# Moving the residual subtraction for the recomputed first-convolution input from the vector engine to GpSimd

A Trainium2 kernel in raw Bass, reviewed for correctness before it was run.

## The reference

~~~python
import numpy as np
import jax
import jax.numpy as jnp
def _softmax(x, axis=-1):
    return jax.nn.softmax(x, axis=axis)
def _gelu(x):
    return jax.nn.gelu(x, approximate=True)
def _silu(x):
    return jax.nn.silu(x)
def _sigmoid(x):
    return jax.nn.sigmoid(x)
def _layernorm(x, axis=-1, eps=1e-05):
    m = jnp.mean(x, axis=axis, keepdims=True)
    v = jnp.var(x, axis=axis, keepdims=True)
    return (x - m) / jnp.sqrt(v + eps)
def _scatter_add(tgt, idx, src, axis=0):
    return tgt.at[idx].add(src)
def _segment_sum(src, seg, n):
    return jax.ops.segment_sum(src, seg, n)
kernel_name = 'mk_conv_preact_d1_conv_nchw128_r2_c775bd'
def setup_inputs(seed: int=0):
    np.random.seed(seed)
    _w = jnp.asarray
    def _rec_inputs():
        import jax
        import jax.numpy as jnp
        _gk = jax.random.key(seed)
        x = -0.0002091 + 1 * jax.random.normal(jax.random.fold_in(_gk, 1), (32, 64, 56, 56), jnp.float32)
        return x
    x = _rec_inputs()
    def _L0_conv_setup():
        import jax, jax.numpy as jnp
        import numpy as np
        from jax import lax
        BN_EPS = 1e-05
        W_BITS = 8
        def quantize_weight(w, bits):
            qmax = 2.0 ** (bits - 1) - 1.0
            scale = jnp.max(jnp.abs(w)) / qmax
            wq = jnp.round(w / scale) * scale
            return w + lax.stop_gradient(wq - w)
        def conv3x3(x, w, b):
            y = lax.conv_general_dilated(x, w, window_strides=(1, 1), padding=((1, 1), (1, 1)), dimension_numbers=('NCHW', 'OIHW', 'NCHW'))
            return y + b[None, :, None, None]
        def batchnorm(x, gamma, beta):
            mu = jnp.mean(x, axis=(0, 2, 3), keepdims=True)
            var = jnp.var(x, axis=(0, 2, 3), keepdims=True)
            xhat = (x - mu) * lax.rsqrt(var + BN_EPS)
            return gamma[None, :, None, None] * xhat + beta[None, :, None, None]
        key = jax.random.key(seed)
        ks = jax.random.split(key, 5)
        N, C, H, W = (32, 64, 56, 56)
        x = jax.random.normal(ks[0], (N, C, H, W), dtype=jnp.float32)
        w1 = jax.random.normal(ks[1], (C, C, 3, 3), dtype=jnp.float32) * 0.05
        b1 = jax.random.normal(ks[2], (C,), dtype=jnp.float32) * 0.01
        w2 = jax.random.normal(ks[3], (C, C, 3, 3), dtype=jnp.float32) * 0.05
        b2 = jax.random.normal(ks[4], (C,), dtype=jnp.float32) * 0.01
        return {'x': x, 'w1': w1, 'b1': b1, 'gamma1': jnp.ones((C,), jnp.float32), 'beta1': jnp.zeros((C,), jnp.float32), 'w2': w2, 'b2': b2, 'gamma2': jnp.ones((C,), jnp.float32), 'beta2': jnp.zeros((C,), jnp.float32)}
    _L0_conv_all = _L0_conv_setup()
    _L0_conv_in = {k: v for k, v in _L0_conv_all.items() if k in ('w1', 'b1', 'gamma1', 'beta1', 'w2', 'b2', 'gamma2', 'beta2')}
    del _L0_conv_all
    return {'x': x, 'L0_conv_w1': _L0_conv_in['w1'], 'L0_conv_b1': _L0_conv_in['b1'], 'L0_conv_gamma1': _L0_conv_in['gamma1'], 'L0_conv_beta1': _L0_conv_in['beta1'], 'L0_conv_w2': _L0_conv_in['w2'], 'L0_conv_b2': _L0_conv_in['b2'], 'L0_conv_gamma2': _L0_conv_in['gamma2'], 'L0_conv_beta2': _L0_conv_in['beta2']}
def reference(x, L0_conv_w1, L0_conv_b1, L0_conv_gamma1, L0_conv_beta1, L0_conv_w2, L0_conv_b2, L0_conv_gamma2, L0_conv_beta2):
    import jax
    import jax.numpy as jnp
    def _L0_conv_ref(x, w1, b1, gamma1, beta1, w2, b2, gamma2, beta2):
        import jax, jax.numpy as jnp
        import numpy as np
        from jax import lax
        BN_EPS = 1e-05
        W_BITS = 8
        def quantize_weight(w, bits):
            qmax = 2.0 ** (bits - 1) - 1.0
            scale = jnp.max(jnp.abs(w)) / qmax
            wq = jnp.round(w / scale) * scale
            return w + lax.stop_gradient(wq - w)
        def conv3x3(x, w, b):
            y = lax.conv_general_dilated(x, w, window_strides=(1, 1), padding=((1, 1), (1, 1)), dimension_numbers=('NCHW', 'OIHW', 'NCHW'))
            return y + b[None, :, None, None]
        def batchnorm(x, gamma, beta):
            mu = jnp.mean(x, axis=(0, 2, 3), keepdims=True)
            var = jnp.var(x, axis=(0, 2, 3), keepdims=True)
            xhat = (x - mu) * lax.rsqrt(var + BN_EPS)
            return gamma[None, :, None, None] * xhat + beta[None, :, None, None]
        identity = x
        out = conv3x3(x, quantize_weight(w1, W_BITS), b1)
        out = jax.nn.relu(batchnorm(out, gamma1, beta1))
        out = conv3x3(out, quantize_weight(w2, W_BITS), b2)
        out = batchnorm(out, gamma2, beta2)
        out = jax.nn.relu(out + identity)
        return out
    def _gn(v, G=32, eps=1e-05):
        B_, C_, H_, W_ = v.shape
        g = v.reshape(B_, G, C_ // G, H_, W_)
        m = jnp.mean(g, axis=(2, 3, 4), keepdims=True)
        s = jnp.var(g, axis=(2, 3, 4), keepdims=True)
        return ((g - m) / jnp.sqrt(s + eps)).reshape(v.shape)
    def _ln_c(v, eps=1e-06):
        m = jnp.mean(v, axis=1, keepdims=True)
        s = jnp.var(v, axis=1, keepdims=True)
        return (v - m) / jnp.sqrt(s + eps)
    def _ln_t(v, eps=1e-05):
        m = jnp.mean(v, axis=-1, keepdims=True)
        s = jnp.var(v, axis=-1, keepdims=True)
        return (v - m) / jnp.sqrt(s + eps)
    def _to_tokens(v):
        B_, C_, H_, W_ = v.shape
        return v.reshape(B_, C_, H_ * W_).transpose(0, 2, 1)
    def _from_tokens(t, like):
        B_, C_, H_, W_ = like.shape
        return t.transpose(0, 2, 1).reshape(B_, C_, H_, W_)
    x = x + _L0_conv_ref(_gn(x), L0_conv_w1, L0_conv_b1, L0_conv_gamma1, L0_conv_beta1, L0_conv_w2, L0_conv_b2, L0_conv_gamma2, L0_conv_beta2)
    return x
_drawn_inputs = setup_inputs
def setup_inputs(seed=0):
    import zlib
    import numpy as np
    out = dict(_drawn_inputs(seed))
    spreads = {'L0_conv_gamma1': (1.0, 0.2),
     'L0_conv_beta1': (0.0, 0.1),
     'L0_conv_gamma2': (1.0, 0.2),
     'L0_conv_beta2': (0.0, 0.1)}
    factors = {}
    for name, (base, spread) in spreads.items():
        noise = np.random.default_rng([zlib.crc32(name.encode()), seed]).standard_normal(out[name].shape)
        drawn = base * np.exp(spread * noise) if base else spread * noise
        out[name] = jnp.asarray(drawn.astype(out[name].dtype))
    for name, factor in factors.items():
        out[name] = (out[name] * factor).astype(out[name].dtype)
    return out
~~~

## The kernel before

This version passed the check below.

Parts that the change does not touch are left out, as marked.

~~~python
from contextlib import ExitStack
import concourse.bass as bass
from concourse import mybir
F32 = mybir.dt.float32
F16 = mybir.dt.float16
BF16 = mybir.dt.bfloat16
U32 = mybir.dt.uint32
ALU = mybir.AluOpType
ACT = mybir.ActivationFunctionType
AX = mybir.AxisListType
P = 128
GN_EPS = 1e-5
BN_EPS = 1e-5
QMAX = 127.0
ROUND = 12582912.0
GN_SCALE = 512.0
GN_GAIN = GN_SCALE * 2.0 ** 0.5
ROOT_GAIN = GN_SCALE * 2.0
BN_SCALE = 64.0
SCALE_FLOOR = 1e-12
def conv_block_kernel(nc, x, w1, b1, g1, be1, w2, b2, g2, be2, out):
    NIMG, C, H, W = x.shape
    assert C == 64 and H == 56 and W == 56 and NIMG == 32
    NP = NIMG // 2
    PIX = H * W
    J = H // 2
    KB = J + 1
    AREA = 2 * KB * W
    RB = 7
    CH = RB * W
    NQ = J // RB
    NT = C * 9
    RES = 13
    SPILL = NP - RES
    LEAD = 2
    NJ = 2
    NPC = 5
    BUF = (0, 1, 2, 1)
    GN_CHUNK = 8 * W
    NGN = PIX // GN_CHUNK
    PAIR2 = [*range(SPILL, NP), *range(SPILL)]
    SLOT2 = [t + SPILL if t < RES - SPILL else t - (RES - SPILL) for t in range(NP)]
    IN_PSUM = 1
    AGAIN = (7, 11)
    RELOADED = {NP - 1: 5}
    ORDER3 = (SPILL, NP - 1, *range(SPILL + 1, SPILL + 6), 0, *range(SPILL + 6, SPILL + 9), 1, *range(SPILL + 9, NP - 1), 2)
    assert sorted(ORDER3) == list(range(NP))
    PAIR3 = [PAIR2[t] for t in ORDER3]
    SLOT3 = [None if u == IN_PSUM or u in AGAIN else SLOT2[ORDER3[RELOADED.get(u, u)]] for u in range(NP)]
    FREE = SLOT2[NP - 1]
    TWO_PASS = (0, 4, 5, 6, 8, 9, 10)
    RING = [u for u in range(NP) if u not in TWO_PASS]
    CUTS0 = [0, CH, 2 * CH, 4 * CH, 6 * CH, PIX]
    PARTS0 = len(CUTS0) - 1
    STORES = [PARTS0, 2, 2, 2, 2, 2, 1, 1, 2, 2, 1, 1, 1, 1, 1, 1]
    KEPT = SPILL - len(AGAIN)
    STRIP = AREA - PIX
    EARLY = RES * STRIP
    IN_STRIPS = 4
    CUTS2 = {u: (0, EARLY if u == IN_STRIPS else PIX // 2, PIX) for u in TWO_PASS}
    ACT_MADE = [*((t, j) for t in range(3) for j in range(1, 4)), (4, None)]
    SUMMED = [(4, 0), (4, 2), (4, 3)] + [(t, q) for t in range(5, 13) for q in (1, 0, 2, 3)] + [(13, 0), (13, 2), (14, 0), (14, 2), (15, 0)]
    BN_PLAN = {4: [(0, 0)], 5: [(0, 1), (0, 2)], 6: [(0, 3), (1, 0)], 7: [(1, 1), (1, 2)], 8: [(1, 3), (2, 0)],
               9: [(2, 1), (2, 2)], 10: [(2, 3), (3, 0)], 11: [(3, 1), (3, 2)], 12: [(3, 3)],
               14: [(4, 1), (13, 1), (13, 3), (14, 1)], 15: [(14, 3), (15, 1), (15, 2), (15, 3)]}
    BN_ORDER = [[r for t in sorted(BN_PLAN) for r in BN_PLAN[t]], [(t, q) for t in range(NP) for q in range(NQ)]]
    BN_GROUPS = ((16, 22, 23, 24), (16, 32, 48, 60, 63, 64))
    assert sorted([*SUMMED, *BN_ORDER[0]]) == BN_ORDER[1]
    SPILL_AT = (6, 8, 10)
    LOAD_BEHIND = {0: (5,), 1: (6,), 2: (7, 8), 3: (9, 10), 4: (11,), 5: (12,)}
    with ExitStack() as ctx:
        def sb(name, shape, dt):
            return ctx.enter_context(nc.sbuf_tensor(name, shape, dt))
        def psum(name, shape, dt):
            return ctx.enter_context(nc.psum_tensor(name, shape, dt))
        def sem(name):
            return ctx.enter_context(nc.semaphore(name))
        y1_spill = nc.dram_tensor("y1_spill", [SPILL, P, AREA], F32, kind="Internal").ap()
        y2_spill = nc.dram_tensor("y2_spill", [KEPT, P, PIX], F32, kind="Internal").ap()
# ... lines 80 to 99 left out
        pos_round = part(1)[0:C]
        ysums = part(2 * len(SUMMED)).rearrange("p (k n) -> p k n", k=2)
        ytotal = part(2)
        squares = [part(CH).bitcast(BF16).rearrange("p (s m) -> p s m", s=2) for _ in range(2)]
# ... lines 104 to 138 left out
        bn_raw = sb("bn_raw", [P, 2, 8], F32)
        again_w = sb("again_w", [P, 3 + len(AGAIN) + 2], F32)
        conv_ps = psum("conv_ps", [P, NQ, 2, 512], F32)
        stat_ps = conv_ps[:, NQ - 1, 0]
# ... lines 143 to 178 left out
        evacuated = [sem(f"evacuated{n}") for n in (1, 2)]
        bn_seen = [sem(f"bn_seen{n}") for n in (1, 2)]
        squared = sem("squared")
        half_taken = sem("half_taken")
        half_seen = sem("half_seen")
        bn_step = [sem(f"bn_step{n}") for n in (1, 2)]
        bn_sums = [sem(f"bn_sums{n}") for n in (1, 2)]
        bn_combined = [sem(f"bn_combined{n}") for n in (1, 2)]
        bn_chain = [sem(f"bn_chain{n}") for n in (1, 2)]
        bn_var_ready = [sem(f"bn_var_ready{n}") for n in (1, 2)]
        bn_sd_ready = [sem(f"bn_sd_ready{n}") for n in (1, 2)]
        bn_coef_ready = [sem(f"bn_coef_ready{n}") for n in (1, 2)]
        halo_done = sem("halo_done")
        y1_spilled = [sem(f"y1_spilled{n}") for n in range(SPILL)]
        y1_loaded = [sem(f"y1_loaded{n}") for n in range(SPILL)]
        y2_spilled = [sem(f"y2_spilled{n}") for n in range(KEPT)]
        strips_loaded = sem("strips_loaded")
        y2_loaded = [sem(f"y2_loaded{n}") for n in range(KEPT)]
        skip_coef = sem("skip_coef")
        again_coef = sem("again_coef")
        first_shift = sem("first_shift")
        first_moved = sem("first_moved")
        x3_loaded = [sem(f"x3_loaded{u}") for u in range(NP)]
        first_affine_ready = sem("first_affine_ready")
        two_affine_ready = sem("two_affine_ready")
        diag_clear = sem("diag_clear")
        skip_diag_ready = sem("skip_diag_ready")
        scale_diag_ready = sem("scale_diag_ready")
        part_diag_ready = sem("part_diag_ready")
        kept_warm = sem("kept_warm")
        seeded = sem("seeded")
        skip_added = sem("skip_added")
        two_summed = sem("two_summed")
        last_affine = sem("last_affine")
        two_out = sem("two_out")
        ring_out = sem("ring_out")
        again_act1 = sem("again_act1")
        again_hi1 = sem("again_hi1")
        again_lo1 = sem("again_lo1")
        again_conv1 = sem("again_conv1")
        again_hi2 = sem("again_hi2")
        again_act2 = sem("again_act2")
        again_lo2 = sem("again_lo2")
        again_conv2 = sem("again_conv2")
        stored = [sem(f"stored{u}") for u in range(NP)]
        A1, B1, A2, B2 = bn_w[:, 0, 8:9], bn_w[:, 0, 9:10], bn_w[:, 1, 8:9], bn_w[:, 1, 9:10]
        def pair_view(t, i):
            return t[2 * i:2 * i + 2].rearrange("n c h w -> (n c) (h w)")
        def piece(ap, ph, j):
            flat = lambda a: a.rearrange("p s r w -> p s (r w)")
            if ph == 0:
                v = ap[:, 0:2 * (J - 1) * W].rearrange("p (s r w) -> p s r w", s=2, w=W)
                first, stop = ((0, 10), (10, 17), (17, 24), (24, J - 1))[j]
                return [flat(v[:, :, first:stop])] + ([ap[:, 2 * (J - 1) * W:PIX]] if j == 3 else [])
            v = ap.rearrange("p (s r w) -> p s r w", s=2, w=W)
            first, stop = ((0, 9), (9, 16), (16, 23), (23, KB))[j]
            return [flat(v[:, :, first:stop])]
        def whole(ap, ph):
            return ap[:, 0:PIX] if ph == 0 else ap
        def slot_of(ph, t):
            return slots[:, (t % RES) if ph == 0 else SLOT2[t]]
        first_beta, first_b = (again_w[:, 3 + len(AGAIN) + n:4 + len(AGAIN) + n] for n in range(2))
        def hi_of(t):
            return split[:, t % 2, 0]
        def lo_of(t):
            return split[:, t % 2, 1]
        def round_rows(slot, ph, q):
            if ph == 0:
                v = slot.rearrange("p (s m) -> p s m", s=2)[:, :, W:]
            else:
                v = slot[:, 0:PIX].rearrange("p (s m) -> p s m", s=2)
            return v[:, :, q * CH:(q + 1) * CH]
        def slot3(u):
            return slots[:, SLOT3[u]]
        halves = [split[:, k].rearrange("p h a -> p (h a)").bitcast(F32) for k in range(2)]
        x3 = [ap[:, 0:PIX] for ap in (
            slots[:, FREE], halves[0], halves[1], slots[:, FREE], slot3(0), slots[:, FREE], slot3(2), xa, slot3(3), slots[:, FREE],
            slot3(4), slot3(0), slot3(2), xa, slot3(3), slots[:, FREE])]
        AGAIN_J = J - 2
        AGAIN_TOP = 2 * RB + 3
        again1 = [ap.bitcast(F16)[:, 0:2 * PIX].rearrange("p (h m) -> p h m", h=2) for ap in (halves[0], halves[0])]
        again_fp32 = [ap[:, 0:PIX] for ap in (halves[1], halves[1])]
        again2 = [ap.bitcast(F16).rearrange("p (h m) -> p h m", h=2) for ap in (halves[1], halves[1])]
        spread_ps = stat_ps[:, 0:C]
# ... lines 263 to 270 left out
        def banked(ap, u, k):
            if u == IN_PSUM or u in AGAIN:
                return rounds_of(ap, k, k + 1)
            return ap[:, 2 * k * CH:2 * (k + 1) * CH].rearrange("p (s m) -> p s m", s=2)
        def sums_in(k):
            return conv_ps[:, k, :, 0:CH]
        def out_of(u):
            return x3[u] if u == IN_PSUM or u in AGAIN else slot3(u)[:, 0:PIX]
        def again_parts(ap, n):
            v = ap[:, 0:2 * AGAIN_J * W].rearrange("p (s m) -> p s m", s=2)
            if n == 0:
# ... lines 282 to 302 left out
        def _(sp):
# ... lines 304 to 334 left out
            for n in range(KEPT):
                t = n + len(AGAIN)
                sp.wait_ge(evacuated[1], NQ * (t + 1))
                sp.dma_start(y2_spill[n], slots[:, SLOT2[t], 0:PIX]).then_inc(y2_spilled[n], 16)
            for t in range(SPILL):
                sp.wait_ge(evacuated[1], NQ * (t + SPILL + 1))
                sp.wait_ge(bn_seen[1], NQ * (t + 1))
                if t >= len(AGAIN):
                    sp.wait_ge(y2_spilled[t - len(AGAIN)], 16)
                sp.dma_start(slots[:, SLOT2[NP - SPILL + t]], y1_spill[t]).then_inc(y1_loaded[t], 16)
            def load(u):
# ... lines 346 to 382 left out
            def store_ring(u):
                n = NQ // STORES[u]
                for first in range(0, NQ, n):
                    sp.wait_ge(ring_out, nth(u, first + n - 1))
                    if u == IN_PSUM or u in AGAIN:
                        view = lambda ap: rounds_of(ap, first, first + n)
                    else:
# ... lines 390 to 428 left out
            for u in range(NP):
                wait_stored(u)
        @block.gpsimd
        def _(pool):
            def evacuation_scale(n):
                pool.wait_ge(qscale_ready, n + 1)
                nc.gpsimd.tensor_scalar(evac_scale[:, n:n + 1], qscale[:, n:n + 1],
                                        1.0 / (GN_SCALE, BN_SCALE)[n], None, ALU.mult).then_inc(evac_scale_ready, 1)
                pool.wait_ge(evac_scale_ready, n + 1)
            nc.gpsimd.memset(identf, 0.0).then_inc(consts_set, 1)
            pool.wait_ge(consts_set, 1)
            nc.gpsimd.memset(ones, 1.0).then_inc(consts_set, 1)
            nc.gpsimd.memset(wmat[1][:, :, :], 0.0).then_inc(consts_set, 1)
            nc.gpsimd.memset(neg_half, -0.5).then_inc(consts_set, 1)
            nc.gpsimd.memset(bn_avg[:, :], 0.0).then_inc(consts_set, 1)
            nc.gpsimd.memset(neg_round, -ROUND).then_inc(consts_set, 1)
            nc.gpsimd.memset(pos_round, ROUND).then_inc(consts_set, 1)
            pool.wait_ge(consts_set, 7)
            evacuation_scale(0)
            pool.wait_ge(eye_made, 1)
            for a in range(4):
                rows = slice(32 * a, 32 * a + 32)
                for h in range(2):
                    cols = slice(C * h + 32 * (a % 2), C * h + 32 * (a % 2) + 32)
                    nc.gpsimd.tensor_scalar(bn_avg[rows, cols], eye[rows, :], 0.5 / (NP * NQ), None,
                                            ALU.mult).then_inc(averages_made, 1)
                    pool.wait_ge(averages_made, 2 * a + h + 1)
            STEPS = 7
            for t in range(NJ, NP):
                m = t % 2
                base = STEPS * (t - NJ)
                tmp = lambda c: gn_tmp[:, m, c:c + 1]
                pool.wait_ge(gn_swapped, t + 1)
                nc.gpsimd.tensor_tensor(tmp(0), gn_mv[:, m, 0:1], gn_swap[:, m, 0:1], ALU.subtract).then_inc(gn_pool, 1)
                nc.gpsimd.tensor_tensor(gn_sum[:, m, :], gn_mv[:, m, :], gn_swap[:, m, :], ALU.add).then_inc(gn_pool, 1)
                pool.wait_ge(gn_pool, base + 1)
                nc.gpsimd.tensor_scalar(tmp(1), tmp(0), tmp(0), 0.5, ALU.mult, ALU.mult).then_inc(gn_pool, 1)
                pool.wait_ge(gn_pool, base + 3)
                nc.gpsimd.tensor_scalar(tmp(2), gn_sum[:, m, 1:2], tmp(1), 2 * GN_EPS, ALU.add, ALU.add).then_inc(gn_pool, 1)
                pool.wait_ge(gn_pool, base + 4)
                nc.gpsimd.tensor_tensor(tmp(3), tmp(2), neg_half, ALU.pow).then_inc(gn_pool, 1)
                pool.wait_ge(gn_pool, base + 5)
                nc.gpsimd.tensor_scalar(tmp(4), tmp(3), tmp(3), tmp(2), ALU.mult, ALU.mult).then_inc(gn_pool, 1)
                pool.wait_ge(gn_pool, base + 6)
                nc.gpsimd.tensor_scalar(tmp(5), tmp(4), -0.5 * GN_GAIN, 1.5 * GN_GAIN, ALU.mult, ALU.add).then_inc(gn_pool, 1)
                pool.wait_ge(gn_pool, base + 7)
                nc.gpsimd.tensor_tensor(gn_s_all[:, t:t + 1], tmp(5), tmp(3), ALU.mult).then_inc(gn_scale_ready, 1)
                pool.wait_ge(gn_scale_ready, t - NJ + 1)
                nc.gpsimd.tensor_scalar(gn_b_all[:, t:t + 1], gn_s_all[:, t:t + 1], gn_sum[:, m, 0:1], -0.5, ALU.mult,
                                        ALU.mult).then_inc(gn_coef_ready, 1)
            evacuation_scale(1)
            pool.wait_ge(wmat_ready, 2)
            pool.wait_ge(round_done[0], NQ * NP)
            nc.gpsimd.memset(skip_diag, 0.0).then_inc(diag_clear, 1)
            pool.wait_ge(diag_clear, 1)
            pool.wait_ge(skip_coef, 1)
            for h in range(2):
                half = slice(C * h, C * h + C)
                nc.gpsimd.tensor_scalar(skip_diag[half, half], bn_avg[half, half], skip_s[half, PAIR3[IN_PSUM]:PAIR3[IN_PSUM] + 1],
                                        2.0 * NP * NQ, ALU.mult, ALU.mult).then_inc(skip_diag_ready, 1)
            pool.wait_ge(skip_diag_ready, 2)
            pool.wait_ge(bn_sums[1], len(BN_GROUPS[1]))
            nc.gpsimd.memset(bn_flat, 0.0).then_inc(diag_clear, 1)
            pool.wait_ge(diag_clear, 2)
            pool.wait_ge(bn_coef_ready[1], 1)
            for h in range(2):
                half = slice(C * h, C * h + C)
                nc.gpsimd.tensor_scalar(scale_diag[half, half], bn_avg[half, half], A2[half], 2.0 * NP * NQ, ALU.mult,
                                        ALU.mult).then_inc(scale_diag_ready, 1)
            pool.wait_ge(scale_diag_ready, 2)
            for h in range(2):
                half = slice(C * h, C * h + C)
                nc.gpsimd.tensor_scalar(part_diag[half, half], bn_avg[half, half], 2.0 * NP * NQ / GN_SCALE, None,
                                        ALU.mult).then_inc(part_diag_ready, 1)
        @block.scalar
        def _(sc):
            sc.dma_start(wraw[0], w1.rearrange("o i a b -> o (i a b)")).then_inc(weights_loaded[0], 16)
            for r, v in enumerate((b1, g1, be1, b2, g2, be2)):
                sc.dma_start(par_rows[r:r + 1].rearrange("r (h c) -> r h c", h=2),
                             v.rearrange("(r c) -> r c", r=1).unsqueeze(1).to_broadcast([1, 2, C])).then_inc(params_loaded, 16)
            sc.dma_start(wraw[1], w2.rearrange("o i a b -> o (i a b)")).then_inc(weights_loaded[1], 16)
            def affine(ph, t):
                if ph == 0:
                    return ACT.Identity, gn_b_all[:, t:t + 1], gn_s_all[:, t:t + 1]
                return ACT.Relu, B1, A1
            def wait_source(ph, t):
                if ph == 0:
                    sc.wait_ge(gn_coef_ready, t + 1)
                elif t >= NP - SPILL:
                    sc.wait_ge(y1_loaded[t - (NP - SPILL)], 16)
                else:
                    sc.wait_ge(halo_done, 32 * (PAIR2[t] + 1))
            def hi_whole(ph, t):
                func, bias, scale = affine(ph, t)
                wait_source(ph, t)
                nc.scalar.activation(whole(hi_of(t), ph), whole(slot_of(ph, t), ph), func, bias=bias,
                                     scale=scale).then_inc(hi_ready[ph], NQ)
            def hi_piece(ph, t, j):
                func, bias, scale = affine(ph, t)
                if j == 0:
                    wait_source(ph, t)
                for h, a in zip(piece(hi_of(t), ph, j), piece(slot_of(ph, t), ph, j)):
                    if (ph, t, j) == (0, 0, 0):
                        h, a = h[:, 0], a[:, 0]
                    ins = nc.scalar.activation(h, a, func, bias=bias, scale=scale)
                ins.then_inc(hi_ready[ph], 1)
            def hi_and_act(t, j):
                hi_piece(0, t, j)
                func, bias, scale = affine(0, t)
                for a in piece(slot_of(0, t), 0, j):
                    ins = nc.scalar.activation(a, a, func, bias=bias, scale=scale)
                ins.then_inc(act_ready, 1)
            def act_whole(t):
                func, bias, scale = affine(0, t)
# ... lines 543 to 686 left out
            def again_affine(r):
                i = PAIR3[AGAIN[r]]
                return again_w[:, 3 + r:4 + r], gn_s_all[:, i:i + 1]
            def make_act1(r, n):
                bias, scale = again_affine(r)
                if r == 1:
                    sc.wait_ge(again_conv2, NQ)
                sc.wait_ge(again_coef, len(AGAIN))
                sc.wait_ge(x3_loaded[AGAIN[r]], 16)
                sc.wait_ge(ring_out, nth(2, NQ - 1))
                for a, xs in zip(again_parts(again_fp32[r], n), again_parts(x3[AGAIN[r]], n)):
                    ins = nc.scalar.activation(a, xs, ACT.Identity, bias=bias, scale=scale)
                ins.then_inc(again_act1, 1)
            def make_hi1(r, n):
                bias, scale = again_affine(r)
                if r == 0:
                    sc.wait_ge(stored[IN_PSUM], 16 * STORES[IN_PSUM])
                else:
                    sc.wait_ge(skip_added, nth(AGAIN[0], NQ - 1))
                for h, xs in zip(again_parts(again1[r][:, 0], n), again_parts(x3[AGAIN[r]], n)):
                    ins = nc.scalar.activation(h, xs, ACT.Identity, bias=bias, scale=scale)
                ins.then_inc(again_hi1, 1)
            def make_act2(r, q):
                sc.wait_ge(again_coef, len(AGAIN) + 2)
                if q == 0:
                    sc.wait_ge(again_lo1, 2 * r + 2)
                sc.wait_ge(again_conv1, NQ * r + q + 1)
                src = again_sums1(q)
# ... lines 715 to 717 left out
            def seed_again(r, q):
                sc.wait_ge(again_coef, len(AGAIN) + 3)
                sc.wait_ge(again_conv2, NQ * r + q + 1)
                nc.scalar.activation(sums_in(q), sums_in(q), ACT.Identity, bias=again_w[:, 2:3],
# ... lines 722 to 782 left out
        def _(dve):
            def chain(semaphore):
                n = 0
                def step(ins):
                    nonlocal n
                    n += 1
                    ins.then_inc(semaphore, 1)
                    dve.wait_ge(semaphore, n)
                return step
# ... lines 792 to 846 left out
            def gn_stats(t, first=0, stop=NGN):
# ... lines 848 to 857 left out
                if stop == NGN:
                    ins.then_inc(gn_tuples, 1)
            def gn_aggregate(t):
                m = t % 2
# ... lines 862 to 894 left out
            def act(ph, t, j=None):
# ... lines 896 to 901 left out
                for a, s in zip(views(area_of(ph, t, j)), views(slot_of(ph, t))):
                    ins = nc.vector.tensor_scalar(a, s, scale, bias, ALU.mult, ALU.add)
                ins.then_inc(direct_act[ph], 1)
                acted[ph] += 1
            def first_hi_half():
# ... lines 907 to 909 left out
            def lo(ph, t, j=None):
# ... lines 911 to 917 left out
                else:
                    dve.wait_ge(direct_act[ph], acted[ph])
                for a, h, l in zip(views(area_of(ph, t, j)), views(hi_of(t)), views(lo_of(t))):
                    if ph == 0:
                        ins = nc.vector.tensor_tensor(l, a, h, ALU.subtract)
                    else:
                        ins = nc.vector.scalar_tensor_tensor(out=l, in0=a, scalar=0.0, in1=h, op0=ALU.max, op1=ALU.subtract)
                ins.then_inc(lo_ready[ph], NQ if j is None else 1)
            def act_and_lo(ph, t, j=None):
                act(ph, t, j)
# ... lines 928 to 930 left out
            def bn_stats(ph, *rounds):
                for t, q in rounds:
# ... lines 933 to 949 left out
                    for s in range(2):
                        if last and s == 1:
                            ins.then_inc(half_seen, 1)
                            dve.wait_ge(half_taken, 1)
                        ins = nc.vector.bn_stats(bn_tup[:, 2 * (n - first) + s, :], rows[s])
                    ins.then_inc(bn_seen[ph], 1)
                    taken[ph] += 1
                    if n + 1 == BN_GROUPS[ph][g]:
                        bn_accumulate(ph, first, n + 1)
            def bn_accumulate(ph, first, stop):
# ... lines 960 to 962 left out
                step(nc.vector.bn_aggr(bn_mv[:, :], bn_tup[:, 0:2 * (stop - first), :].rearrange("p a b -> p (a b)")))
                ins = nc.vector.scalar_tensor_tensor(out=second, in0=mean, scalar=mean, in1=second, op0=ALU.mult, op1=ALU.add)
                if stop == BN_GROUPS[ph][-1]:
                    ins.then_inc(bn_sums[ph], 1)
                    return
                step(ins)
                nc.vector.scalar_tensor_tensor(out=bn_acc[ph][:, :], in0=bn_mv[:, :], scalar=float(stop - first),
                                               in1=bn_acc[ph][:, :], op0=ALU.mult, op1=ALU.add).then_inc(bn_sums[ph], 1)
                dve.wait_ge(bn_sums[ph], BN_GROUPS[ph].index(stop) + 1)
            def bn_add_summed():
                step = bn_steps[0]
                dve.wait_ge(evacuated[0], NQ * (NP - 1) + 1)
                dve.wait_ge(squared, len(SUMMED))
                step(nc.vector.tensor_reduce(ytotal, ysums, AX.X, ALU.add))
                step(nc.vector.scalar_tensor_tensor(out=bn_acc[0][:, :], in0=ytotal, scalar=0.5 / CH, in1=bn_acc[0][:, :],
# ... lines 978 to 986 left out
            def bn_coefficients(ph):
# ... lines 988 to 992 left out
                dve.wait_ge(bn_combined[ph], 1)
                step(nc.vector.tensor_scalar(v(2), mean, mean, second, ALU.mult, ALU.subtract))
                nc.vector.tensor_scalar(neg_var, v(2), 0.0, raw_part(ph, 6), ALU.min, ALU.subtract).then_inc(bn_var_ready[ph], 1)
                step(nc.vector.tensor_scalar(neg_mean, mean, raw_part(ph, 7), raw_part(ph, 0), ALU.mult, ALU.add))
                dve.wait_ge(bn_sd_ready[ph], 1)
# ... lines 998 to 1009 left out
            def skip_coefficients():
                for r, u in enumerate(AGAIN):
                    i = PAIR3[u]
                    nc.vector.tensor_copy(again_w[:, 3 + r:4 + r], gn_b_all[:, i:i + 1]).then_inc(again_coef, 1)
                nc.vector.tensor_scalar(again_w[:, 0:1], A1, evac_scale[:, 0:1], None, ALU.mult).then_inc(again_coef, 1)
                nc.vector.tensor_scalar(again_w[:, 1:2], A1, par[:, 0:1], B1, ALU.mult, ALU.add).then_inc(again_coef, 1)
                dve.wait_ge(again_coef, len(AGAIN))
                nc.vector.tensor_scalar(skip_s[:, :], gn_s_all[:, :], 1.0 / GN_SCALE, None, ALU.mult).then_inc(skip_coef, 1)
                nc.vector.tensor_scalar(gn_b_all[:, :], gn_b_all[:, :], 1.0 / GN_SCALE, None, ALU.mult).then_inc(skip_coef, 1)
# ... lines 1019 to 1114 left out
            for t in range(1, NP):
                bn_stats(1, (t - 1, 3))
                if t == NP - 1:
                    bn_to_raw(1)
                if t == 1:
                    skip_coefficients()
                    raw_constants(1, NQ * (NP - 1))
                if t + 1 < NP:
                    act_and_lo(1, t + 1)
                bn_stats(1, (t, 0), (t, 1), (t, 2))
            bn_stats(1, (NP - 1, 3))
            bn_coefficients(1)
            def in_two(u, cols):
                xs, y = x3[u][:, cols], out_of(u)[:, cols]
                return (slots[:, :, PIX:AREA], strips(y)) if u == IN_STRIPS and cols.start == 0 else (xs, y)
            def sum_and_add(u, cols, affine_ready, n):
                xs, y = in_two(u, cols)
                dve.wait_ge(affine_ready, n)
                nc.vector.scalar_tensor_tensor(out=y, in0=xs, scalar=skip_s[:, PAIR3[u]:PAIR3[u] + 1], in1=y, op0=ALU.mult,
                                               op1=ALU.add).then_inc(two_summed, 1)
            def relu_and_add(u, cols, n):
                xs, y = in_two(u, cols)
                dve.wait_ge(two_summed, n)
                nc.vector.scalar_tensor_tensor(out=y, in0=y, scalar=0.0, in1=xs, op0=ALU.max, op1=ALU.add).then_inc(two_out, 1)
            def two_pass(u, step):
                k = step // 2
                n = first_two(u) + k + 1
                if (u, step) == (IN_STRIPS, 0):
                    dve.wait_ge(strips_loaded, 16)
                elif step == (2 if u == IN_STRIPS else 0):
                    dve.wait_ge(x3_loaded[u], 16)
                if step % 2 == 0:
                    sum_and_add(u, half_of(u, k), two_affine_ready, n - PARTS0)
                else:
                    relu_and_add(u, half_of(u, k), n)
            def finish(u, k):
                dve.wait_ge(skip_added, nth(u, k))
                nc.vector.scalar_tensor_tensor(out=banked(out_of(u), u, k), in0=sums_in(k), scalar=0.0, in1=banked(x3[u], u, k),
                                               op0=ALU.max, op1=ALU.add).then_inc(ring_out, 1)
            def again_low1(r, n):
                dve.wait_ge(again_act1, 2 * r + n + 1)
                dve.wait_ge(again_hi1, 2 * r + n + 1)
                for l, a, h in zip(again_parts(again1[r][:, 1], n), again_parts(again_fp32[r], n), again_parts(again1[r][:, 0], n)):
                    ins = nc.vector.tensor_tensor(l, a, h, ALU.subtract)
                ins.then_inc(again_lo1, 1)
            def again_low2(r, q):
                dve.wait_ge(again_hi2, NQ * r + q + 1)
                dve.wait_ge(again_act2, NQ * r + q + 1)
                nc.vector.scalar_tensor_tensor(out=again_rows2(again2[r][:, 1], q), in0=again_sums1(q), scalar=0.0,
                                               in1=again_rows2(again2[r][:, 0], q), op0=ALU.max,
                                               op1=ALU.subtract).then_inc(again_lo2, 1)
            dve.wait_ge(x3_loaded[0], 16)
            for k in range(PARTS0):
                cols = slice(CUTS0[k], CUTS0[k + 1])
                if k == 0:
                    sum_and_add(0, cols, first_moved, 1)
                else:
                    sum_and_add(0, cols, first_affine_ready, k)
                relu_and_add(0, cols, k + 1)
            for u in (1, 2, 3):
                dve.wait_ge(x3_loaded[u], 16 * (PARTS0 if u == 3 else 1))
                for k in range(NQ):
                    finish(u, k)
            for r, (first, second, third) in enumerate(((4, 5, 6), (8, 9, 10))):
                u = AGAIN[r]
                again_low1(r, 0)
                again_low1(r, 1)
                two_pass(first, 0)
                two_pass(first, 1)
                again_low2(r, 0)
                two_pass(first, 2)
                again_low2(r, 1)
                two_pass(first, 3)
                two_pass(second, 0)
                again_low2(r, 2)
                two_pass(second, 1)
                again_low2(r, 3)
                two_pass(second, 2)
                two_pass(second, 3)
                finish(u, 0)
                two_pass(third, 0)
                finish(u, 1)
                two_pass(third, 1)
                two_pass(third, 2)
                finish(u, 2)
                two_pass(third, 3)
                finish(u, 3)
            for u in range(12, NP):
                dve.wait_ge(x3_loaded[u], 16)
                for k in range(NQ):
                    finish(u, k)
        @block.tensor
        def _(pe):
            def keep_warm(n, count):
                for _ in range(count):
                    nc.tensor.matmul(conv_ps[:, 0, 0, 0:CH], wmat[n][:, 0:2, :].rearrange("p t o -> p (t o)"),
                                     wmat[n][:, :, :].rearrange("p t o -> p (t o)")[:, 0:CH], start=True, stop=True)
            def spread_absmax(n):
                pe.wait_ge(absmax_ready, n + 1)
                nc.tensor.transpose(spread_ps, wabsb, identf).then_inc(absmax_spread, 1)
            def weight_transposes(n):
                for tap in range(9):
                    if tap in (0, 5):
                        pe.wait_ge(quantised, 2 * n + (1 if tap == 0 else 2))
                    for h in range(2):
                        mm = nc.tensor.transpose(wt_ps[C * h:C * h + C, tap * C:tap * C + C], wq[n][:, tap, :], identb)
                mm.then_inc(transposed, 1)
            TAPS = ((1, 1), (1, 0), (1, 2), (0, 1), (0, 0), (0, 2), (2, 1), (2, 0), (2, 2))
# ... lines 1223 to 1305 left out
            def bn_combine(ph):
                pe.wait_ge(averages_made, 8)
                pe.wait_ge(bn_sums[ph], len(BN_GROUPS[ph]) - 1)
                if ph == 1:
                    pe.wait_ge(bn_seen[1], NQ * NP)
                nc.tensor.matmul(combined_ps, bn_avg[:, :], bn_acc[ph][:, :], start=ph == 0, stop=False, skip_group_check=ph == 1)
                pe.wait_ge(bn_sums[ph], len(BN_GROUPS[ph]))
                nc.tensor.matmul(combined_ps, bn_avg[:, :], bn_mv[:, :], start=False, stop=True,
                                 skip_group_check=ph == 1).then_inc(bn_combined[ph], 1)
            pe.wait_ge(evacuated[0], NQ * NP - 3)
            pe.wait_ge(squared, len(SUMMED))
            pe.wait_ge(wmat_ready, 2)
            keep_warm(1, 11)
# ... lines 1319 to 1325 left out
            bn_combine(1)
            pe.wait_ge(bn_sums[1], len(BN_GROUPS[1]))
            for _ in range(40):
                mm = nc.tensor.matmul(conv_ps[:, NQ - 1, 1, CH + 8:512], wmat[1][:, 0:2, :].rearrange("p t o -> p (t o)"),
# ... lines 1330 to 1351 left out
            def add_parts(r, q):
                pe.wait_ge(part_diag_ready, 2)
                pe.wait_ge(seeded, nth(AGAIN[r], q))
                for h in range(2):
                    for part in range(2):
                        mm = nc.tensor.matmul(sums_in(q)[:, h], part_diag, rounds_of(again1[r][:, part], q, q + 1)[:, h], start=False,
                                              stop=True, skip_group_check=True)
                mm.then_inc(skip_added, 1)
            def again_tile1(r, q, part, n, a, b, last):
                ky, kx = TAPS[n]
                w0, w1 = max(0, 1 - kx), min(W, W + 1 - kx)
                lhs = wmat[0][C * a:C * a + C, ky * 3 + kx, :]
                rows = again1[r][C * a:C * a + C, part].rearrange("p (r w) -> p r w", w=W)
                whole_bank = conv_ps[C * b:C * b + C, q, a, 0:CH + W].rearrange("p (r w) -> p r w", w=W)
                bank = whole_bank[:, 1:] if q == 0 else whole_bank[:, :RB]
# ... lines 1367 to 1392 left out
            def again_round1(r, q):
                half = 1 if q < 2 else 2
                pe.wait_ge(again_hi1, 2 * r + half)
                pe.wait_ge(ring_out, nth(RING[RING.index(AGAIN[r]) - 1], q))
                for part in range(2):
                    if part == 1:
                        pe.wait_ge(again_lo1, 2 * r + half)
                    for n in range(9):
                        for a in range(2):
# ... lines 1402 to 1414 left out
            for u in (2, 3):
                add_sums(u)
            for r in range(len(AGAIN)):
                for q in range(NQ):
                    again_round1(r, q)
# ... lines 1420 to 1426 left out
_INS = ['x', 'L0_conv_w1', 'L0_conv_b1', 'L0_conv_gamma1', 'L0_conv_beta1',
        'L0_conv_w2', 'L0_conv_b2', 'L0_conv_gamma2', 'L0_conv_beta2']
def kernel(**inputs):
# ... lines 1430 to 1435 left out
    for name in _INS:
        a = _np.ascontiguousarray(inputs[name])
        arrays[f"in_{name}_dram"] = a
        args.append(nc.dram_tensor(f"in_{name}_dram", a.shape, _mybir.dt.from_np(a.dtype), kind="ExternalInput").ap())
    shape = inputs["x"].shape
    args.append(nc.dram_tensor("out_0_dram", shape, _mybir.dt.float32, kind="ExternalOutput").ap())
# ... lines 1442 to 1445 left out
~~~

## The change

In the last phase two image pairs are convolved again, and their normalised input is split into an fp16 high part and an fp16 remainder. The change takes the remainder subtraction off the vector engine, which is busy with the two-pass and ring outputs, and gives it to GpSimd once GpSimd has finished the diagonal matrices. GpSimd runs the pieces one at a time, with a new semaphore `again_rest` between the two pieces of the second part. It still raises `again_lo1` once per part, so the consumers keep their waits.

~~~diff
--- before.py
+++ after.py
@@ -214,8 +214,9 @@
         ring_out = sem("ring_out")
         again_act1 = sem("again_act1")
         again_hi1 = sem("again_hi1")
         again_lo1 = sem("again_lo1")
+        again_rest = sem("again_rest")
         again_conv1 = sem("again_conv1")
         again_hi2 = sem("again_hi2")
         again_act2 = sem("again_act2")
         again_lo2 = sem("again_lo2")
@@ -499,8 +500,21 @@
             for h in range(2):
                 half = slice(C * h, C * h + C)
                 nc.gpsimd.tensor_scalar(part_diag[half, half], bn_avg[half, half], 2.0 * NP * NQ / GN_SCALE, None,
                                         ALU.mult).then_inc(part_diag_ready, 1)
+            def again_low1(r, n):
+                pool.wait_ge(again_act1, 2 * r + n + 1)
+                pool.wait_ge(again_hi1, 2 * r + n + 1)
+                views = [again_parts(again1[r][:, 1], n), again_parts(again_fp32[r], n), again_parts(again1[r][:, 0], n)]
+                if n == 1:
+                    nc.gpsimd.tensor_tensor(*(v[1] for v in views), ALU.subtract).then_inc(again_rest, 1)
+                    pool.wait_ge(again_rest, r + 1)
+                nc.gpsimd.tensor_tensor(*(v[0] for v in views), ALU.subtract).then_inc(again_lo1, 1)
+                pool.wait_ge(again_lo1, 2 * r + n + 1)
+            pool.wait_ge(part_diag_ready, 2)
+            for r in range(len(AGAIN)):
+                for n in range(2):
+                    again_low1(r, n)
         @block.scalar
         def _(sc):
             sc.dma_start(wraw[0], w1.rearrange("o i a b -> o (i a b)")).then_inc(weights_loaded[0], 16)
             for r, v in enumerate((b1, g1, be1, b2, g2, be2)):
@@ -1150,14 +1164,8 @@
             def finish(u, k):
                 dve.wait_ge(skip_added, nth(u, k))
                 nc.vector.scalar_tensor_tensor(out=banked(out_of(u), u, k), in0=sums_in(k), scalar=0.0, in1=banked(x3[u], u, k),
                                                op0=ALU.max, op1=ALU.add).then_inc(ring_out, 1)
-            def again_low1(r, n):
-                dve.wait_ge(again_act1, 2 * r + n + 1)
-                dve.wait_ge(again_hi1, 2 * r + n + 1)
-                for l, a, h in zip(again_parts(again1[r][:, 1], n), again_parts(again_fp32[r], n), again_parts(again1[r][:, 0], n)):
-                    ins = nc.vector.tensor_tensor(l, a, h, ALU.subtract)
-                ins.then_inc(again_lo1, 1)
             def again_low2(r, q):
                 dve.wait_ge(again_hi2, NQ * r + q + 1)
                 dve.wait_ge(again_act2, NQ * r + q + 1)
                 nc.vector.scalar_tensor_tensor(out=again_rows2(again2[r][:, 1], q), in0=again_sums1(q), scalar=0.0,
@@ -1176,10 +1184,8 @@
                 for k in range(NQ):
                     finish(u, k)
             for r, (first, second, third) in enumerate(((4, 5, 6), (8, 9, 10))):
                 u = AGAIN[r]
-                again_low1(r, 0)
-                again_low1(r, 1)
                 two_pass(first, 0)
                 two_pass(first, 1)
                 again_low2(r, 0)
                 two_pass(first, 2)
~~~

## The check

The check is the build for the chip, then a run in the instruction-level simulator with its race detector on. The run must end, and the outputs must be finite and agree with the reference within bounds. The ways it can end:

A. it passes
B. a data race: two accesses to the same memory (SBUF, PSUM or DRAM) that nothing orders, a PSUM bank conflict among them
C. a semaphore race: a wait that different increments can meet, or an increment or clear that is not ordered with a wait and can change what the wait sees
D. deadlock or hang: instructions wait on each other for ever, whether the build finds the cycle, the simulator stops, or the run times out
E. NaN or inf turns up in an output or on the way
F. wrong values: finite, but they differ from the reference by more than the check allows
G. a read of memory that was never written or still holds another tile's data, or an access out of bounds
H. the build refuses the kernel: no space, an operand or instruction that the hardware rules do not allow, or a check of the builder such as low-precision accumulation
I. the chip stops the program with an error

## The review, before the run

**Inputs of the subtraction.** `again_fp32[r]` (in `halves[1]`) and the high part of `again1[r]` (in `halves[0]`) are written by ScalarE. GpSimd waits `again_act1` and `again_hi1` at `2 * r + n + 1`, the same values the vector engine used. Each semaphore rises once per part, so it reads 1 to 4 over the two trips. Safe.

**Output, r = 0.** The remainder goes into `halves[0]`, which was `x3[1]` and is also the source of that pair's store. `make_hi1` waits `stored[IN_PSUM]` before it raises `again_hi1`, so GpSimd's write follows the store. `halves[1]` held `x3[2]`; `make_act1` waits `ring_out` at `nth(2, NQ - 1)`. Safe.

**Output, r = 1.** Both trips share the buffers. `make_hi1(1, n)` waits `skip_added` at `nth(AGAIN[0], NQ - 1)`. That follows the last `add_parts` matmul reading both halves of `again1[0]`. GpSimd writes only after `again_hi1` reaches 3. Safe.

**Overwriting `again_fp32`.** `again2` lies in `halves[1]`. Its ScalarE writer is held by `sc.wait_ge(again_lo1, 2 * r + 2)` at `q == 0`. The vector engine's `again_low2` waits `again_hi2` and `again_act2`, so it inherits that order. It does not need its own program order after the subtraction. `make_act1(1, n)` waits `again_conv2` at `NQ`, which is further down the same chain.

**Pieces within a part.** This is the place that deserves the least trust, because the body of `again_parts` is cut. With `AGAIN_J` = 26 and `AGAIN_TOP` = 17, the first part should be rows 0–16 and 26–42 in one strided view. Rounds 0 and 1 need rows 0–14 and 26–42, the latter including the extra halo row, so one view suffices. The second part should be rows 17–25 and 43–51 in one view, plus the tail rows 52–55. That matches indexing only `v[0]` for n = 0, and `v[1]` then `v[0]` for n = 1.

**Completion count.** On the second part the tail raises `again_rest`, GpSimd waits `r + 1`, and only then issues the piece that raises `again_lo1`. A value of `2 * r + 2` therefore covers both pieces. GpSimd also waits each `again_lo1`, so increments cannot overtake each other. TensorE's `2 * r + half` and ScalarE's `2 * r + 2` keep their meaning.

**What the vector engine lost.** It no longer waits for `again_act1` and `again_hi1` before `two_pass(first, 0)`. The two-pass work touches `slot3`, `FREE` and the strips, guarded by `x3_loaded`, `strips_loaded` and `two_affine_ready`; it does not touch `halves`. `finish(7, k)` overwrites `xa`, which ScalarE reads to make both parts. It waits `skip_added`, which follows `seeded`, `again_hi1` and `again_lo1`, the last raised only after GpSimd saw `again_act1`. The same holds for pair 11.

**Deadlock.** GpSimd's earlier work ends with `part_diag` and needs nothing from the recomputation. The vector engine only loses waits, so no cycle appears. The diagonals TensorE needs are issued before the first subtraction.

**Engine rules.** All operands are in SBUF, as the Trainium skill's GPSIMD Engine Reference requires. The partitions of inputs and output match, so no core reads another's partitions. The argument order (out, fp32, fp16, subtract) is kept. Both forms compute in fp32 and round to fp16, so the numbers stay. One extra semaphore is unlikely to pass the limit. The shared SBUF port with VectorE costs time only.

**Remaining doubt.** The cut SP and ScalarE schedules could lean on the old vector-engine order, but every buffer involved has a visible explicit chain.

Chances: A 87%, B 5%, C 1%, D 2%, E 0.5%, F 2%, G 0.5%, H 1.5%, I 0.5%.

Forecast: A

## The result

The version passed the check. It also gave the right result on a Trainium2 chip.

## An earlier try

An earlier version of this change failed with a data race:

~~~text
RaceCondition: Serialization hazard (Pool instruction with Q7 core 0 reading SBUF partitions 64-79 then Pool instruction with Q7 core 4 reading SBUF partitions 64-79): the earlier instruction is Pool instruction #156 and engine Pool is only synchronized with Pool instructions through #154 when the current instruction issues; two Q7 cores both reading, or both writing, the same 16 SBUF partitions at the same time can corrupt data and hang the Pool engine (seen on trn2 hardware). Make the Pool engine wait for the earlier instruction's completion before it issues the current one.
Earlier instruction:
I-591 :  PL TensorScalarPtr out=[dt.float16@bn_tup_set+24896:[[384, 64], [1, 64]]] in=[dt.float32@bn_avg_set+8256:[[128, 64], [1, 64]], 0.25] op0=AluOpType.mult reverse0=False op1=AluOpType.bypass reverse1=False apply_transpose=False is_tensor_scalar_addr=False is_scalar_tensor_tensor=False is_tensor_tensor_scan=False negate_second_output=False  update:S[part_diag_ready]++1
Current instruction:
[cut]
~~~

From that version to this one:

~~~diff
--- before.py
+++ after.py
@@ -209,18 +209,19 @@
         seeded = sem("seeded")
         skip_added = sem("skip_added")
         two_summed = sem("two_summed")
         last_affine = sem("last_affine")
         two_out = sem("two_out")
         ring_out = sem("ring_out")
         again_act1 = sem("again_act1")
         again_hi1 = sem("again_hi1")
         again_lo1 = sem("again_lo1")
+        again_rest = sem("again_rest")
         again_conv1 = sem("again_conv1")
         again_hi2 = sem("again_hi2")
         again_act2 = sem("again_act2")
         again_lo2 = sem("again_lo2")
         again_conv2 = sem("again_conv2")
         stored = [sem(f"stored{u}") for u in range(NP)]
         A1, B1, A2, B2 = bn_w[:, 0, 8:9], bn_w[:, 0, 9:10], bn_w[:, 1, 8:9], bn_w[:, 1, 9:10]
         def pair_view(t, i):
             return t[2 * i:2 * i + 2].rearrange("n c h w -> (n c) (h w)")
@@ -497,21 +498,25 @@
                                         ALU.mult).then_inc(scale_diag_ready, 1)
             pool.wait_ge(scale_diag_ready, 2)
             for h in range(2):
                 half = slice(C * h, C * h + C)
                 nc.gpsimd.tensor_scalar(part_diag[half, half], bn_avg[half, half], 2.0 * NP * NQ / GN_SCALE, None,
                                         ALU.mult).then_inc(part_diag_ready, 1)
             def again_low1(r, n):
                 pool.wait_ge(again_act1, 2 * r + n + 1)
                 pool.wait_ge(again_hi1, 2 * r + n + 1)
-                for l, a, h in zip(again_parts(again1[r][:, 1], n), again_parts(again_fp32[r], n), again_parts(again1[r][:, 0], n)):
-                    ins = nc.gpsimd.tensor_tensor(l, a, h, ALU.subtract)
-                ins.then_inc(again_lo1, 1)
+                views = [again_parts(again1[r][:, 1], n), again_parts(again_fp32[r], n), again_parts(again1[r][:, 0], n)]
+                if n == 1:
+                    nc.gpsimd.tensor_tensor(*(v[1] for v in views), ALU.subtract).then_inc(again_rest, 1)
+                    pool.wait_ge(again_rest, r + 1)
+                nc.gpsimd.tensor_tensor(*(v[0] for v in views), ALU.subtract).then_inc(again_lo1, 1)
+                pool.wait_ge(again_lo1, 2 * r + n + 1)
+            pool.wait_ge(part_diag_ready, 2)
             for r in range(len(AGAIN)):
                 for n in range(2):
                     again_low1(r, n)
         @block.scalar
         def _(sc):
             sc.dma_start(wraw[0], w1.rearrange("o i a b -> o (i a b)")).then_inc(weights_loaded[0], 16)
             for r, v in enumerate((b1, g1, be1, b2, g2, be2)):
                 sc.dma_start(par_rows[r:r + 1].rearrange("r (h c) -> r h c", h=2),
                              v.rearrange("(r c) -> r c", r=1).unsqueeze(1).to_broadcast([1, 2, C])).then_inc(params_loaded, 16)
~~~

## Which parts matter

Each of these was run through the same check:

- the change without its part at lines 503 to 503 (from `@block.scalar`) of the kernel before: deadlocked ("DeadlockException: Deadlock detected! / simulate(): machine quiescent with 40 timeline(s) still parked — deadlock: /   core 0 I-1113: parked on SemWait { wait: SyncWait { sync_type: semaphore, id: 226, ant_name: Some("again_lo1"), wait_mode: sem_ge_imm, wait_value: Some(2), wait_reg: None }, receive_overhead_ns: 4 }")
- the change without its part at lines 1154 to 1159 (from `def again_low1(r, n):`) of the kernel before: passed the check

## Why

**Pool against Pool: the place an earlier try got wrong.** That try went from the `part_diag` loop into the subtractions with no wait on `part_diag_ready`. The tool named an earlier Pool instruction that updates `part_diag_ready`. Its input offset 8256 is 64 * 128 + 64, partition 64 and column 64 of `bn_avg`, and its factor 0.25 is `2.0 * NP * NQ / GN_SCALE`. It is therefore the `h = 1` trip.

The message has core 0 reading partitions 64-79 for that instruction and core 4 reading them for the later one. An operand that starts at partition 64 is thus served from core 0 upward, while a 128-partition operand has core 4 there. The printed input of the earlier instruction is `bn_avg`, while the subtractions read `again_fp32` and `again1`. The hazard goes by cores and partitions, so the bytes need not be shared.

The waits on `again_act1` and `again_hi1` did not help: no `part_diag_ready` wait shows in the visible producers for `r = 0`. The new line `pool.wait_ge(part_diag_ready, 2)` holds Pool until both `part_diag` instructions are complete.

**Pool between its own subtractions.** The same repair added `pool.wait_ge(again_rest, r + 1)` and `pool.wait_ge(again_lo1, 2 * r + n + 1)`, and moved `v[1]` ahead of `v[0]`. The last piece now raises `again_lo1` after the other piece is known complete. `again_rest` rises once per `r`, so `r + 1` is exact; `again_lo1` rises once per part and ends at 4. The tool text stops at one hazard and its current instruction is cut, so it does not show whether these waits were needed. Each wait taken out alone: not run.

**The increments that consumers need.** In code order, `make_act2` in the ScalarE program contains `sc.wait_ge(again_lo1, 2 * r + 2)`, and TensorE's `again_round1` contains `pe.wait_ge(again_lo1, 2 * r + half)`. The only increments come from Pool's `again_low1`, whose calls end the Pool program. With that Pool code left out and the vector engine's calls already gone, nothing raises `again_lo1`. The run deadlocked on it at value 2, which matches ScalarE's wait at `r = 0`.

Leaving the old vector-engine definition in place passed, because nothing calls it. Leaving its calls in as well would have given `again_lo1` two sources of increments (not run).

**Reuse of `halves[1]`.** `again2` overlays `again_fp32`. The vector engine once had its own program order between the subtraction and `again_low2`. Before the change and after it, `dve.wait_ge(again_act2, NQ * r + q + 1)` carries the order, since `make_act2` at `q == 0` waits for both `again_lo1` increments of that `r`.

**Reuse of `halves[0]`.** For `r = 1` Pool writes where `add_parts` read for `r = 0`. `make_hi1` waits `sc.wait_ge(skip_added, nth(AGAIN[0], NQ - 1))`, and Pool waits for `again_hi1` to reach 3. For `r = 0` the wait on `stored[IN_PSUM]` protects the earlier store. Without these, Pool could overwrite rows still being read (not run).

**Numbers.** The operands and their order are unchanged, and the Trainium skill's GPSIMD Engine Reference says the ordinary elementwise path computes in fp32. The comparison passed.

**Not settled.** The body of `again_parts` is cut, so the exact rows of each piece are inferred. The end of `make_act2` is cut too, so that it raises `again_act2` is inferred. Nothing shown measures a gain in time.

## On a chip

This version gave the right result on a Trainium2 chip, but that does not show that every new Pool wait is needed there. The earlier try is shown only through the race detector; the tool message says its hazard can corrupt data and hang the Pool engine and was seen on trn2 hardware. Whether that try would have misbehaved on a chip was not run.

## The review in hindsight

The forecast was right. What it rested on was tracing both overlays, `halves[0]` through `skip_added` and `halves[1]` through `again_lo1` and `again_act2`, and seeing that the vector engine keeps its order through semaphores once the subtraction has left its queue. The count of `again_rest` and `again_lo1` was also right.

There is a real flaw. The review says "The partitions of inputs and output match, so no core reads another's partitions." That compares operands within one instruction. It assumes the core follows from the partition alone and does not compare with the instruction in front. `part_diag[half, half]` with `half = slice(C * h, C * h + C)` starts at partition 64 for `h = 1`, while the first subtraction starts at 0. The earlier try shows that this pair is a hazard.

The review cites "The diagonals TensorE needs are issued before the first subtraction" only against deadlock, and never names `pool.wait_ge(part_diag_ready, 2)`. By its own argument the version without that line would have passed as well. The change of start partition between neighbouring Pool instructions, and the new wait between them, could both be read from the diff and the kernel.

## What to carry to other kernels

When work moves onto GpSimd, check each new instruction against every earlier Pool instruction not yet known complete, not only against other engines. If an operand of each, both read or both written, start at different partitions and reach the same group of 16 partitions, wait for the earlier one to complete, even when they share no bytes. When a producer changes engine, confirm that its increments exist in exactly one program, and that every order the old engine gave by its queue is now carried by a semaphore chain.
